# A change to a kernel

A Trainium2 kernel in raw Bass. Each change is traced through the code before it is run; then its result is given, and at the end why.

## The inputs

From the reference program:

~~~python
kernel_name = 'mk_perceiver_d2_seqx_r2_4e9af7'
~~~

The reference program's inputs, by name, type and shape:

~~~text
x: float32 [2, 128, 512]
ctx_1024: float32 [2, 2048, 512]
mask_Bx1xSxS2_ff0: float32 [2, 1, 128, 2048]
L0_xattn_cos: float32 [2048, 32]
L0_xattn_sin: float32 [2048, 32]
L0_xattn_ln_lat_g: float32 [512]
L0_xattn_ln_lat_b: float32 [512]
L0_xattn_ln_ctx_g: float32 [512]
L0_xattn_ln_ctx_b: float32 [512]
L0_xattn_Wq: float32 [512, 1024]
L0_xattn_Wkv: float32 [512, 2048]
L0_xattn_Wo: float32 [1024, 512]
L0_xattn_bo: float32 [512]
L0_attn_wq: float32 [512, 512]
L0_attn_bq: float32 [512]
L0_attn_wk: float32 [512, 512]
L0_attn_bk: float32 [512]
L0_attn_wv: float32 [512, 512]
L0_attn_bv: float32 [512]
L0_attn_wp: float32 [512, 512]
L0_attn_bp: float32 [512]
L0_ffn_weight: float32 [512, 512]
L1_xattn_wo_w: float32 [512, 512]
L1_xattn_wo_b: float32 [512]
L1_attn_query_mat: float32 [512, 16, 64]
L1_attn_key_mat: float32 [512, 16, 64]
L1_attn_value_mat: float32 [512, 16, 64]
L1_attn_linear_m1: float32 [1024, 512]
L1_ffn_W1: float32 [8, 512, 2048]
L1_ffn_b1: float32 [8, 2048]
L1_ffn_W2: float32 [8, 2048, 512]
L1_ffn_b2: float32 [8, 512]
L1_ffn_Wr: float32 [512, 8]
L1_ffn_br: float32 [8]
~~~

## The kernel

This version passes the check below. Parts that the changes do not touch are left out, as marked.

~~~python
from contextlib import ExitStack
import concourse.bass as bass
from concourse import mybir
F32 = mybir.dt.float32
F32R = mybir.dt.float32r
ACT = mybir.ActivationFunctionType
ALU = mybir.AluOpType
AX = mybir.AxisListType
P = 128
NB = 2
D = 512
KD = D // P
# ... lines 13 to 20 left out
NQ = 4
# ... lines 22 to 38 left out
def program(nc, I, out):
    top = ExitStack()
    with top:
# ... lines 42 to 81 left out
        with nc.Block() as block:
            @block.sync
            def _(sp):
                for b in range(NB):
                    sp.dma_start(resid[:, b, :], I["x"][b]).then_inc(consts_in, 16)
                sp.dma_start(ident[:], I["ident"]).then_inc(consts_in, 16)
            @block.vector
            def _(dve):
                dve.memset(ones_row[:], 1.0).then_inc(ones_set, 1)
        cross_attention_rotary(nc, I, locals())
        behind_cross_attention(nc, I, locals())
        stored = sem("stored")
        with nc.Block() as block:
            @block.sync
            def _(sp):
                for b in range(NB):
                    sp.dma_start(out[b], resid[:, b, :]).then_inc(stored, 16)
                sp.wait_ge(stored, 16 * NB)
def behind_cross_attention(nc, I, env):
    sem = env["sem"]
    place = env["place"]
    env["x1_k"] = place("x1_k", [P, 2, S], 141)
    env["x1_mask"] = place("x1_mask", [P, NB, S], 157)
    env["x1_val"] = place("x1_val", [P, 2, NCH, P], 173)
    env["sa1_wq"], env["sa1_wk"] = (place(f"sa1_{n}", [P, KD, 1024], kb) for n, kb in (("wq", 0), ("wk", 16)))
    env["sa1_wv"], env["sa1_wp"] = place("sa1_wv", [P, KD, 1024], 141), place("sa1_wp", [P, 8, D], 157)
    env["sa1_wp_in"] = sem("sa1_wp_in")
    env["w1_raw"], env["w2_raw"] = place("w1_raw", [P, 2, KD, 512], 32), place("w2_raw", [P, 2, 4, D], 48)
    env["w1_in"], env["w2_in"] = ([sem(f"{n}_in{r}") for r in range(2)] for n in ("w1", "w2"))
    env["mo_b2"] = place("mo_b2", [E_MOE, D], 138.5)
    latents(nc, I, env)
def cross_attention_rotary(nc, I, env):
    sem, sb_in, ps_in = env["sem"], env["sb_in"], env["ps_in"]
    resid, ident, ones_row = env["resid"], env["ident"], env["ones_row"]
    normed, normed_T, norm_both = env["normed"], env["normed_T"], env["norm_both"]
    consts_in = env["consts_in"]
    ln_stats, ln_mv, ln_var, ln_std, ln_rstd = (env["ln_" + n] for n in ("stats", "mv", "var", "std", "rstd"))
    ln_s = env["ln_sem"]
    NC = NB * 4
    NT = NC * NQ
    QT = 2 * TOK
    with ExitStack() as st:
# ... lines 124 to 130 stand in the diff
        s = {n: sem("x0_" + n) for n in names}
        s_wq, s_wk = ([s[f"{n}_in{i}"] for i in range(2)] for n in ("wq", "wk"))
        place = env["place"]
        NWB = 7
        wv_raw = place("wv_raw", [P, NWB, 2, 512], 0)
        wv_lo, wv_hi = (place(n, [P, NWB, 2, 512], kb, F32R) for n, kb in (("wv_lo", 0), ("wv_hi", 28)))
        wk_raw = place("wk_raw", [P, 2, KD, 256], 56)
        wk_lo, wk_hi = (place(n, [P, 2, KD, 256], kb, F32R) for n, kb in (("wk_lo", 56), ("wk_hi", 64)))
        ctx_full = place("ctx_full", [P, KD, 512], 72)
        s_lo, s_hi = (place(n, [P, KD, 512], kb, F32R) for n, kb in (("s_lo", 72), ("s_hi", 80)))
        wo = place("x0_wo", [P, 8, D], 72)
        slabs = sb_in(st, "slabs", [P, 88 * 256 + (env["floor"] - env["base"]) // 4])
        ctx_hi = sb_in(st, "ctx_hi", [P, 2, KD, 512], F32R)
        ctx_lo = sb_in(st, "ctx_lo", [P, 2, KD, 512], F32R)
        ctx_raw = sb_in(st, "ctx_raw", [P, 4, D])
        tabs = sb_in(st, "tabs", [P, 2, 512])
        vals = sb_in(st, "vals", [P, 4, H * DH0])
        q_T = sb_in(st, "q_T", [P, NQ, 2, TOK])
        turned = sb_in(st, "turned", [P, 2, 2, 512])
        part = sb_in(st, "part", [P, 2, 512])
        prob = sb_in(st, "prob", [P, 2, 4, 512])
        attn_first = sb_in(st, "attn_T0", [P, 8, P])
        ones = sb_in(st, "ones_col", [P, DH0])
        vecs = sb_in(st, "vecs", [P, 4 * KD])
        lat_g, lat_b = vecs[:, 0:KD], vecs[:, KD:2 * KD]
        ctx_g, ctx_b = vecs[:, 2 * KD:3 * KD], vecs[:, 3 * KD:4 * KD]
        cst = sb_in(st, "cst", [P, 4, 6])
        cmv = sb_in(st, "cmv", [P, 2, 4, 2])
        cva = sb_in(st, "cva", [P, 4])
        csd = sb_in(st, "csd", [P, 4])
        crs = sb_in(st, "crs", [P, 2, 4])
        xst = sb_in(st, "xst", [P, NB, 6])
        xmv = sb_in(st, "xmv", [P, NB, 2])
        xva = sb_in(st, "xva", [P, NB])
        xsd = sb_in(st, "xsd", [P, NB])
        xrs = sb_in(st, "xrs", [P, NB])
        wq = vals[:].rearrange("p c n -> p (c n)").rearrange("p (g k n) -> p g k n", g=NQ, k=KD)
        summed = norm_both[:].rearrange("p a n -> p (a n)").rearrange("p (h t) -> p h t", h=H)
        attn = attn_first[:], ctx_raw[:, 0:2, :].rearrange("p a d -> p (a d)").rearrange("p (k t) -> p k t", k=8)
        den = q_T[:].rearrange("p g a t -> p (g a) t")[:, :, 0:P]
        bo = env["causal"]
        a_of = {"A11": (0, 0, 0), "A12": (0, 1, 0), "A22": (0, 1, 1),
                "S2": (1, 0, 0), "S4": (1, 1, 0), "S3": (1, 0, 1), "S1": (1, 1, 1)}
        w_of = {"B11": 0, "T1": 1, "T2": 2, "T3": 3, "T4": 4, "B21": 5, "B22": 6}
        NWD = 5
        full = {n: ctx_full[:, 2 * kh:2 * kh + 2, 256 * th:256 * th + 256]
                for n, kh, th in (("A11", 0, 0), ("A12", 1, 0), ("A21", 0, 1), ("A22", 1, 1))}
        k_ps = ps_in(st, "k_ps", [P, 2, 512])
        u_ps = ps_in(st, "u_ps", [P, 4, 512])
        o_ps = ps_in(st, "o_ps", [P, 2, 512])
        block = st.enter_context(nc.Block())
        @block.sync
        def _(sp):
            def load_ctx(n):
                if n >= 1:
                    sp.wait_ge(s["ctp"], 4 * n)
                sp.dma_start(ctx_raw[:], I["ctx_rows"][n * 512:(n + 1) * 512, :]
                             .rearrange("(c p) d -> p c d", p=P)).then_inc(s["ctx_in"], 16)
            def load_tab(n):
                if n >= 1:
                    sp.wait_ge(s["rope"], 24 * n)
                c = n % 4
                sp.dma_start(tabs[:], I["rot_tabs"][c * P:(c + 1) * P, :]
                             .rearrange("p (a n) -> p a n", a=2)).then_inc(s["tab_in"], 16)
            def load_wq(g):
                sp.dma_start(wq[:, g, :, :], I["wq_rows"][g * P:(g + 1) * P, :]
                             .rearrange("p (k n) -> p k n", k=KD)).then_inc(s_wq[g // 2], 16)
            def load_wv(i, to):
                sp.dma_start(wv_raw[:, to, :, :], I["wv_rows"][i * P:(i + 1) * P, :]
                             .rearrange("p (k n) -> p k n", k=2)).then_inc(s["wv_in"], 16)
            def load_wk(t):
# ... lines 202 to 209 stand in the diff
                load_wq(g)
            load_wk(0)
            load_wk(1)
            load_tab(0)
            for i, to in ((0, "B11"), (2, "T3"), (3, "B22"), (1, "B21")):
                load_wv(i, w_of[to])
            load_ctx(1)
# ... lines 217 to 228 stand in the diff
            sp.wait_ge(s["bo_added"], NB)
            sp.dma_start(env["causal"][:], I["causal4"]).then_inc(env["small_in"], 16)
            sp.wait_ge(s["v_mm"], 2 * NWB * NC)
            sp.dma_start(wo[:], rows4("wo0")).then_inc(s["wo_in"], 16)
            for n, w in env["sa0_w"].items():
                sp.dma_start(w[:], rows4("sa0_" + n)).then_inc(env["sa0_w_in"], 16)
            sp.wait_ge(s["k_mm"], 2 * NT)
            for n in ("sa0_bias", "sa0_bp", "sa0_bv", "sa0_rc", "sa0_rs"):
                sp.dma_start(env[n][:], I[n]).then_inc(env["sa0_w_in"], 16)
            sp.dma_start(env["sgn_w"][:], rows4("sgn_w")).then_inc(env["sa0_w_in"], 16)
        def stats(dve, n):
            dve.wait_ge(s["ctx_in"], 16 * (n + 1))
            for c in range(4):
                dve.bn_stats(cst[:, c, :], ctx_raw[:, c, :]).then_inc(s["c_step"], 1)
        def spread(dve, n):
            dve.wait_ge(s["c_step"], 13 * n + 4)
            for c in range(4):
                dve.bn_aggr(cmv[:, n % 2, c, :], cst[:, c, :]).then_inc(s["c_step"], 1)
            dve.wait_ge(s["c_step"], 13 * n + 8)
            dve.tensor_scalar(cva[:], cmv[:, n % 2, :, 1], EPS, None, ALU.add).then_inc(s["c_var"], 1)
        def center(dve, n):
            dve.wait_ge(s["c_std"], n + 1)
            dve.reciprocal(crs[:, n % 2, :], csd[:]).then_inc(s["c_step"], 1)
            dve.wait_ge(s["c_step"], 13 * n + 9)
            for c in range(4):
                dve.tensor_scalar(ctx_raw[:, c, :], ctx_raw[:, c, :], cmv[:, n % 2, c, 0:1],
                                  crs[:, n % 2, c:c + 1], ALU.subtract, ALU.mult).then_inc(s["c_step"], 1)
        def root(act, n):
            act.wait_ge(s["c_var"], n + 1)
            act.activation(csd[:], cva[:], ACT.Sqrt).then_inc(s["c_std"], 1)
        @block.vector
        def _(dve):
            def low_v(j):
                dve.wait_ge(s["part_hi"], j + 3 if j else 1)
                dve.wait_ge(s["prepared"], (2, 3, 5, 5, 5)[j])
                dve.tensor_tensor(wv_lo[:, j, :, :], wv_raw[:, j, :, :], wv_hi[:, j, :, :],
                                  ALU.subtract).then_inc(s["part_lo"], 1)
            def low_k(t):
                dve.wait_ge(s["wk_hi"], t + 1)
                dve.tensor_tensor(wk_lo[:, t % 2, :, :], wk_raw[:, t % 2, :, :], wk_hi[:, t % 2, :, :],
                                  ALU.subtract).then_inc(s["wk_lo"], 1)
            def sums(n):
                dve.wait_ge(s["csplit"], 4 * n + 4)
                for m, (dst, a, b, op) in enumerate((("A22", "A21", "A22", ALU.add), ("A21", "A11", "A21", ALU.subtract),
                                                     ("A11", "A22", "A11", ALU.subtract),
                                                     ("A12", "A12", "A11", ALU.subtract))):
                    if m:
                        dve.wait_ge(s["part_sum"], 4 * n + m)
                    dve.tensor_tensor(full[dst], full[a], full[b], op).then_inc(s["part_sum"], 1)
            def low_s(n):
                for u in range(2):
                    dve.wait_ge(s["part_hi"], NWB + 2 * n + u + 1)
                    ks = slice(2 * u, 2 * u + 2)
                    dve.tensor_tensor(s_lo[:, ks, :], ctx_full[:, ks, :], s_hi[:, ks, :],
                                      ALU.subtract).then_inc(s["part_lo"], 1)
            def add_products(n, ip):
# ... lines 285 to 287 left out
                dve.wait_ge(s["v_kept"], 2 * v + 1)
                dve.wait_ge(s["v_mm"], NWB * v + 2)
                dve.tensor_tensor(c12, u_ps[:, 1, :], c11, ALU.add).then_inc(s["v_sum"], 1)
                dve.wait_ge(s["v_mm"], NWB * v + 3)
                dve.wait_ge(s["v_sum"], 5 * v + 1)
                dve.tensor_tensor(c22, u_ps[:, 2, :], c12, ALU.add).then_inc(s["v_sum"], 1)
                dve.wait_ge(s["v_mm"], NWB * v + 4)
                dve.wait_ge(s["v_sum"], 5 * v + 2)
                dve.tensor_tensor(c22, u_ps[:, 3, :], c22, ALU.add).then_inc(s["v_sum"], 1)
                dve.wait_ge(s["v_mm"], NWB * v + 6)
                dve.tensor_tensor(c21, u_ps[:, 2, :], c12, ALU.add).then_inc(s["v_sum"], 1)
                dve.wait_ge(s["v_mm"], NWB * v + 7)
                dve.tensor_tensor(c12, u_ps[:, 3, :], c12, ALU.add).then_inc(s["v_sum"], 1)
# ... lines 301 to 307 left out
                dve.wait_ge(s["k_mm"], 2 * t + 1)
                dve.tensor_tensor(turned[:, r, 0, :], k_ps[:, 0, :], cos, ALU.mult).then_inc(s["rope"], 1)
                dve.tensor_tensor(turned[:, r, 1, :], k_ps[:, 0, :], sin, ALU.mult).then_inc(s["rope"], 1)
            def turn_second(t):
                r = t % 2
                cos, sin = tabs[:, 0, :], tabs[:, 1, :]
                dve.wait_ge(s["k_mm"], 2 * t + 2)
                if t >= 1:
                    dve.wait_ge(s["rope"], 6 * t)
                dve.tensor_tensor(part[:, 0, :], k_ps[:, 1, :], sin, ALU.mult).then_inc(s["rope"], 1)
                dve.tensor_tensor(part[:, 1, :], k_ps[:, 1, :], cos, ALU.mult).then_inc(s["rope"], 1)
                dve.wait_ge(s["rope"], 6 * t + 3)
                dve.tensor_tensor(turned[:, r, 0, :], turned[:, r, 0, :], part[:, 0, :],
                                  ALU.subtract).then_inc(s["rope"], 1)
                dve.wait_ge(s["rope"], 6 * t + 4)
                dve.tensor_tensor(turned[:, r, 1, :], turned[:, r, 1, :], part[:, 1, :],
                                  ALU.add).then_inc(s["rope"], 1)
            def clip(t):
                for i in range(4):
                    dve.wait_ge(s["exped"], 4 * t + i + 1)
                    dve.tensor_scalar(prob[:, t % 2, i, :], prob[:, t % 2, i, :], LO_CLIP, HI_CLIP,
                                      ALU.max, ALU.min).then_inc(s["clipped"], 1)
            def add(b):
                dve.wait_ge(s["y"], b + 1)
                dve.wait_ge(s["bo_added"], b + 1)
                dve.tensor_tensor(resid[:, b, :], k_ps[:, b, :], resid[:, b, :], ALU.add).then_inc(s["added"], 1)
            dve.memset(ones[:], 1.0).then_inc(env["ones_set"], 1)
            dve.wait_ge(consts_in, 48)
            step = Chain(dve, s["x_step"])
            for b in range(NB):
                step(dve.bn_stats(xst[:, b, :], resid[:, b, :]))
            for b in range(NB):
                step(dve.bn_aggr(xmv[:, b, :], xst[:, b, :]))
            dve.tensor_scalar(xva[:], xmv[:, :, 1], 1.0 + EPS, EPS * EPS, ALU.mult, ALU.add).then_inc(s["x_var"], 1)
            dve.wait_ge(s["x_std"], 1)
            step(dve.reciprocal(xrs[:], xsd[:]))
            for b in range(NB):
                dve.tensor_scalar(normed[:, b, :], resid[:, b, :], xmv[:, b, 0:1], xrs[:, b:b + 1],
                                  ALU.subtract, ALU.mult).then_inc(s["x_ln"], 1)
            stats(dve, 0)
# ... lines 348 to 380 stand in the diff
                    dve.wait_ge(s["bo_in"], 16)
                    for b in range(NB):
                        dve.tensor_tensor(resid[:, b, :], resid[:, b, :], bo[:], ALU.add).then_inc(s["bo_added"], 1)
                if t == 18:
                    dve.wait_ge(s["den_out"], 2)
                    for u in range(2):
                        half = den[:, 4 * u:4 * u + 4, :]
                        dve.reciprocal(half, half).then_inc(s["recip"], 1)
                if t == 19:
                    for u in range(2):
                        dve.wait_ge(s["recip"], u + 1)
                        dve.wait_ge(s["o_out"], u + 1)
                        half = attn[0][:, 4 * u:4 * u + 4, :]
                        dve.tensor_tensor(half, half, den[:, 4 * u:4 * u + 4, :], ALU.mult).then_inc(s["normalised"], 1)
            for k in range(8):
                if k % 4 == 0:
                    dve.wait_ge(s["weighed"], NT - 2 if k == 0 else NT)
                cols = slice((k % 4) * P, (k % 4) * P + P)
                dve.wait_ge(s["den_mm"], 2 + k // 4 + 1)
                dve.reciprocal(den[:, k, :], u_ps[:, 2 + k // 4, cols]).then_inc(s["recip"], 1)
                dve.wait_ge(s["recip"], 2 + k + 1)
                dve.tensor_tensor(attn[1][:, k, :], o_ps[:, k // 4, cols], den[:, k, :],
                                  ALU.mult).then_inc(s["normalised"], 1)
                if k == 4:
                    add(0)
                    dve.wait_ge(s["added"], 1)
                    dve.bn_stats(ln_stats[:, 0, :], resid[:, 0, :]).then_inc(ln_s["ln_step"], 1)
                elif k == 5:
                    dve.wait_ge(ln_s["ln_step"], 1)
                    dve.bn_aggr(ln_mv[:, 0, :], ln_stats[:, 0, :]).then_inc(ln_s["ln_step"], 1)
                    dve.wait_ge(ln_s["ln_step"], 2)
                    dve.tensor_scalar(ln_var[:, 0:1], ln_mv[:, 0, 1:2], EPS, None, ALU.add).then_inc(ln_s["var"], 1)
            dve.wait_ge(ln_s["std"], 1)
            dve.reciprocal(ln_rstd[:, 0:1], ln_std[:, 0:1]).then_inc(ln_s["ln_step"], 1)
            dve.wait_ge(ln_s["ln_step"], 3)
            dve.tensor_scalar(normed[:, 0, :], resid[:, 0, :], ln_mv[:, 0, 0:1], ln_rstd[:, 0:1],
                              ALU.subtract, ALU.mult).then_inc(ln_s["ln"], 1)
            add(1)
        @block.scalar
        def _(act):
# ... lines 421 to 426 left out
            def high_k(t):
                act.wait_ge(s_wk[t % 2], 16 * (t // 2 + 1))
                if t >= 2:
                    act.wait_ge(s["k_mm"], 2 * (t - 1))
                act.activation(wk_hi[:, t % 2, :, :], wk_raw[:, t % 2, :, :], ACT.Copy).then_inc(s["wk_hi"], 1)
# ... lines 432 to 436 left out
            def context(n, k, bank):
                i = 4 * n + k
                act.wait_ge(s["ctp"], i + 1)
                if n >= 1:
                    act.wait_ge(s["v_mm"], 2 * NWB * n)
                if n >= 2:
                    act.wait_ge(s["k_mm"], 8 * (n - 1))
                for dst in (ctx_full[:, k, :], ctx_hi[:, n % 2, k, :]):
                    ins = act.activation(dst, u_ps[:, bank, :], ACT.Identity, bias=ctx_b[:, k:k + 1],
                                         scale=ctx_g[:, k:k + 1])
                ins.then_inc(s["cfull"], 1)
            def queries(g):
                act.wait_ge(s["q_mm"], g + 1)
                act.activation(q_T[:, g, :, :], k_ps[:, g % 2, :].rearrange("p (a t) -> p a t", a=2), ACT.Copy,
                               scale=0.125).then_inc(s["q_out"], 1)
            def keep_products(n, ip):
                v = 2 * n + ip
                c11 = vals[:, ip, 0:512]
                act.wait_ge(s["v_mm"], NWB * v + 1)
                if n >= 1:
                    act.wait_ge(s["weighed"], 4 * n)
                act.activation(c11, u_ps[:, 0, :], ACT.Copy).then_inc(s["v_kept"], 1)
                act.wait_ge(s["v_sum"], 5 * v + 1)
                act.wait_ge(s["v_mm"], NWB * v + 5)
                act.activation(c11, u_ps[:, 0, :], ACT.Copy).then_inc(s["v_kept"], 1)
            def exponent(t):
                for i in range(4):
                    act.wait_ge(s["score"], 4 * t + i + 1)
                    if t >= 2:
                        act.wait_ge(s["weighed"], t - 1)
                        act.wait_ge(s["summed"], 4 * (t - 1))
                    act.activation(prob[:, t % 2, i, :], u_ps[:, i, :], ACT.Exp).then_inc(s["exped"], 1)
            act.wait_ge(s["x_var"], 1)
            act.activation(xsd[:], xva[:], ACT.Sqrt).then_inc(s["x_std"], 1)
            act.wait_ge(s["vecs_in"], 16)
            for k in range(KD):
                act.wait_ge(s["xT"], k // 2 + 1)
                act.activation(normed_T[:, k, :], k_ps[:, k // 2, (k % 2) * TOK:(k % 2 + 1) * TOK], ACT.Identity,
                               bias=lat_b[:, k:k + 1], scale=lat_g[:, k:k + 1]).then_inc(s["xT_out"], 1)
            root(act, 0)
            queries(0)
            for k in range(KD):
                context(0, k, k)
# ... lines 480 to 489 stand in the diff
                    for k in range(KD):
# ... lines 491 to 497 stand in the diff
                        high_v(w)
                if t < NT and r == 0:
                    high_s(n)
                if t == 18:
                    for u in range(2):
                        act.wait_ge(s["weighed"], 16)
                        act.activation(attn[0][:, 4 * u:4 * u + 4, :],
                                       o_ps[:, u, :].rearrange("p (a t) -> p a t", a=4),
                                       ACT.Copy).then_inc(s["o_out"], 1)
                    for u in range(2):
                        act.wait_ge(s["den_mm"], u + 1)
                        act.activation(den[:, 4 * u:4 * u + 4, :], u_ps[:, 2 + u, :].rearrange("p (a t) -> p a t", a=4),
                                       ACT.Copy).then_inc(s["den_out"], 1)
                if t < NT and r == 2:
                    keep_products(n, 1)
                if t >= 1:
                    exponent(t - 1)
                if t < NT and r == 1:
                    keep_products(n, 0)
            act.wait_ge(ln_s["var"], 1)
            act.activation(ln_std[:, 0:1], ln_var[:, 0:1], ACT.Sqrt).then_inc(ln_s["std"], 1)
            act.wait_ge(ln_s["T"], 1)
            act.activation(normed_T[:, :, 0:P], u_ps[:, 0, :].rearrange("p (k t) -> p k t", k=KD),
                           ACT.Copy).then_inc(ln_s["T_out"], 1)
        @block.gpsimd
        def _(pool):
            def split(n, k):
                i = 4 * n + k
                pool.wait_ge(s["cfull"], i + 1)
                pool.tensor_tensor(ctx_lo[:, n % 2, k, :], ctx_full[:, k, :], ctx_hi[:, n % 2, k, :],
                                   ALU.subtract).then_inc(s["csplit"], 1)
            def add_up(t):
                n, g = t // 4, t % 4
                to = summed[:, 4 * g:4 * g + 4, :]
                pool.wait_ge(s["clipped"], 4 * t + 4)
                if t == 16:
                    pool.wait_ge(s["den_mm"], 2)
                for j in range(4 if t < NT - 1 else 2):
                    src = prob[:, t % 2, :, j * P:(j + 1) * P]
# ... lines 537 to 561 left out
            for t in range(NT + 1):
                n, r = t // 4, t % 4
                ahead = t < NT and n + 1 < NC
# ... lines 565 to 586 left out
        def _(pe):
# ... lines 588 to 596 left out
            def queries(g):
                pe.wait_ge(s_wq[g // 2], 32)
                if g < 2:
                    pe.wait_ge(s["xT_out"], KD)
                else:
                    pe.wait_ge(s["q_out"], g - 1)
                for a in range(2):
                    for k in range(KD):
                        ins = pe.matmul(k_ps[:, g % 2, a * TOK:(a + 1) * TOK], wq[:, g, k, a * P:(a + 1) * P],
                                        normed_T[:, k, :], start=(k == 0), stop=(k == KD - 1))
                ins.then_inc(s["q_mm"], 1)
            def product(n, ip, a, w, bank, start, stop):
                src, kh, th = a_of[a]
                rows = slice(256 * th + ip * P, 256 * th + ip * P + P)
                for kk in range(2):
                    k = 2 * kh + kk
                    hi, lo = ((ctx_hi[:, n % 2, k, rows], ctx_lo[:, n % 2, k, rows]),
                              (s_hi[:, k, rows], s_lo[:, k, rows]))[src]
                    for part_a, part_b in ((hi, wv_hi), (hi, wv_lo), (lo, wv_hi)):
                        ins = pe.matmul(u_ps[:, bank, :], part_a, part_b[:, w_of[w], kk, :],
                                        start=(start and kk == 0 and part_a is hi and part_b is wv_hi),
                                        stop=(stop and kk == 1 and part_a is lo), skip_group_check=True)
                ins.then_inc(s["v_mm"], 1)
            def values(n, ip):
                v = 2 * n + ip
                if ip == 1:
                    pe.wait_ge(s["v_sum"], 5 * v)
                    pe.wait_ge(s["v_kept"], 2 * v)
                for bank, (a, w) in enumerate((("A11", "B11"), ("S2", "T2"), ("S3", "T3"), ("S1", "T1"))):
                    if ip == 0:
                        pe.wait_ge(s["exped"], 16 * n + bank + 1)
                    if n == 0 and ip == 0:
                        pe.wait_ge(s["part_lo"], (1, 3, 4, 4)[bank])
                    if bank == 1:
                        pe.wait_ge(s["part_lo"], NWD + 2 * n + 2)
                    if v == 9 and bank >= 2:
                        pe.wait_ge(s["den_out"], bank - 1)
                    product(n, ip, a, w, bank, True, True)
                pe.wait_ge(s["v_kept"], 2 * v + 1)
                pe.wait_ge(s["prepared"], 7)
                product(n, ip, "A12", "B21", 0, False, True)
                pe.wait_ge(s["v_sum"], 5 * v + 2)
                product(n, ip, "A22", "T4", 2, False, True)
                pe.wait_ge(s["v_sum"], 5 * v + 3)
                product(n, ip, "S4", "B22", 3, False, True)
# ... lines 642 to 648 stand in the diff
                        pe.wait_ge(s["q_out"], 4)
                if t >= 1:
                    pe.wait_ge(s["rope"], 6 * (t - 1) + 2 * a + 2)
                for k in range(KD):
                    ins = split_matmul(pe, k_ps[:, a, :], wk_hi[:, t % 2, k, a * P:(a + 1) * P],
                                       wk_lo[:, t % 2, k, a * P:(a + 1) * P], ctx_hi[:, n % 2, k, :],
                                       ctx_lo[:, n % 2, k, :], k == 0, k == KD - 1)
                ins.then_inc(s["k_mm"], 1)
            def scores(t):
                n, g = t // 4, t % 4
                b = n // 4
                pe.wait_ge(s["rope"], 6 * t + 6)
                if t == 0:
                    pe.wait_ge(s["cfull"], KD)
                else:
                    pe.wait_ge(s["exped"], 4 * t)
                if t % 4 == 1:
                    pe.wait_ge(s["v_sum"], 10 * (n + 1))
                    pe.wait_ge(s["v_kept"], 4 * (n + 1))
                if t % 4 == 2 and n + 1 < NC:
                    pe.wait_ge(s["cfull"], 4 * (n + 1) + 4)
                for j in range(4):
                    cols = slice(j * P, (j + 1) * P)
                    for a in range(2):
                        for i in range(4):
                            rows = slice(32 * i, 32 * i + 32)
                            ins = pe.matmul(u_ps[:, i, cols], turned[rows, t % 2, a, cols],
                                            q_T[rows, g, a, b * P:(b + 1) * P], start=(a == 0), stop=(a == 1))
                            if j == 3 and a == 1:
                                ins.then_inc(s["score"], 1)
            def weigh(t):
                n, g = t // 4, t % 4
                c = n % 4
                pe.wait_ge(s["clipped"], 4 * t + 4)
                if g == 0:
                    pe.wait_ge(s["v_sum"], 10 * (n + 1))
                    pe.wait_ge(s["v_kept"], 4 * (n + 1))
                if t == 16:
                    pe.wait_ge(s["o_out"], 2)
                for j in range(4):
# ... lines 689 to 696 left out
            def denominators(b):
                by_pair = summed.rearrange("p (a r) t -> p a r t", r=2)
                for u in range(2):
                    pe.wait_ge(s["summed"], 64 if b == 0 else 4 * (NT - 2) if u == 0 else 4 * (NT - 1) + 2)
# ... lines 701 to 704 left out
                    if rest:
                        for j in (2, 3):
                            for i in range(4):
                                r, col = i % 2, (2 + i // 2) * P
                                ins = pe.matmul(u_ps[64 * r:64 * r + 64, 3, col:col + P], ones[:],
                                                prob[:, (NT - 1) % 2, i, j * P:(j + 1) * P], start=False,
# ... lines 711 to 730 left out
            queries(0)
            for k in range(KD):
                transposes(0, k, k)
            queries(1)
            queries(2)
            queries(3)
            for t in range(NT + 1):
                n, r = t // 4, t % 4
                if t < NT:
                    if r == 3 and n + 1 < NC:
# ... lines 741 to 743 left out
                    if t == 18:
                        pe.wait_ge(s["v_sum"], 5 * 9)
# ... lines 746 to 753 left out
                if t < NT and r == 1:
                    values(n, 0)
            pe.wait_ge(s["rope"], 6 * NT)
# ... lines 757 to 759 left out
            weigh(NT - 1)
            pe.wait_ge(s["exped"], 4 * NT)
# ... lines 762 to 768 left out
def latents(nc, I, env):
    sem, ps_in, place = env["sem"], env["ps_in"], env["place"]
    resid, ident, ones_row, normed, normed_T = (env[n] for n in ("resid", "ident", "ones_row", "normed", "normed_T"))
    ln_stats, ln_mv, ln_var, ln_std, ln_rstd = (env["ln_" + n] for n in ("stats", "mv", "var", "std", "rstd"))
# ... lines 773 to 783 left out
    x = {n: sem("x1_" + n) for n in
         ("score", "gate", "masked", "top", "exped", "pT", "act_out", "dve_out", "pv", "den", "spread",
# ... lines 786 to 801 left out
    wr, br, b1, before = (env["mo_small"][n] for n in ("wr", "br", "b1", "before"))
# ... lines 803 to 812 left out
    with ExitStack() as st:
# ... lines 814 to 882 left out
        def _(sp):
            def load_keys(n):
                if n >= 2:
                    sp.wait_ge(x["score"], 4 * (4 * (n - 2) + 4))
                sp.dma_start(k_raw[:, n % 2, :], I["ctx_T"][n * P:(n + 1) * P, :]).then_inc(s_k[n % 2], 16)
            def load_values(n):
                if n >= 2:
                    sp.wait_ge(x["pv"], 4 * (n - 2) + 4)
                sp.dma_start(val[:, n % 2, :, :], I["ctx_heads"][n * P:(n + 1) * P, :]
                             .rearrange("p (c n) -> p c n", c=NCH)).then_inc(s_v[n % 2], 16)
            rows = lambda n: I[n].rearrange("(k p) n -> p k n", p=P)
            for n in range(2):
                load_keys(n)
                sp.dma_start(mask[:, n, :], I["mask"][n]).then_inc(s_m[n], 16)
# ... lines 897 to 900 left out
            sp.dma_start(wo_row[:], I["wo1_row"]).then_inc(w_in, 16)
            sp.dma_start(env["mo_b2"][:], I["b2"]).then_inc(env["small_in"], 16)
# ... lines 903 to 915 left out
            for U in range(2):
                for raw, name, got in ((env["w1_raw"], "w1", env["w1_in"]), (env["w2_raw"], "w2", env["w2_in"])):
                    sp.dma_start(raw[:, U, :, :], I[name][U * P:(U + 1) * P, :]
                                 .rearrange("p (k n) -> p k n", k=4)).then_inc(got[U], 16)
            def load(e, j):
                U = e * NU + j
                sp.wait_ge(mo["w1_lo"], U - 1)
                sp.dma_start(w1_raw[:, j % 2, :, :], I["w1"][bass.ds(U * P, P), :]
                             .rearrange("p (k n) -> p k n", k=KD)).then_inc(s1[j % 2], 16)
                sp.wait_ge(mo["w2_lo"], U - 1)
                sp.dma_start(w2_raw[:, j % 2, :, :], I["w2"][bass.ds(U * P, P), :]
# ... lines 927 to 934 left out
        def _(pool):
# ... lines 936 to 949 left out
            for b in range(NB):
                for n in (1, 3):
# ... lines 952 to 954 left out
                    part_of = sc1[:, b, n * D:(n + 1) * D].rearrange("p (h t) -> p h t", h=4)
                    pool.tensor_tensor(part_of, part_of, rden1[:, b, 4 * n:4 * n + 4].unsqueeze(2)
                                       .broadcast_to([P, 4, P]), ALU.mult).then_inc(a1["scaled_pool"], 1)
        @block.tensor
        def _(pe):
# ... lines 960 to 1022 left out
            def signs(j, b, ks):
                pe.wait_ge(s["T_out"], j + 1)
                pe.wait_ge(s["signed"], 1)
                for part_of in (sg_hi, sg_lo):
                    if part_of is sg_lo:
                        pe.wait_ge(s["sg_lo"], b + 1)
                    for k in ks:
                        ins = pe.matmul(bk[b][:, 1, :], part_of[b][:, k, :], sgn_r[:, k, :],
                                        start=(k == 0 and part_of is sg_hi), stop=(k == KD - 1 and part_of is sg_lo))
# ... lines 1032 to 1089 left out
            def widen(n):
                pe.wait_ge(x["spread"], n + 1)
# ... lines 1092 to 1323 left out
            with pe.Fori(0, E // 2 - 1) as i:
                for half in range(2):
                    expert(i * 2 + half + 1, 1 - half)
            expert(E - 1, 1, last=True)
        @block.scalar
        def _(act):
# ... lines 1330 to 1358 left out
            def exp(i):
                n, half, a = i // 8, i % 8 // 4, i % 4
                if i % 8 == 0:
                    act.wait_ge(x["top"], n + 1)
                    if n >= 2:
                        act.wait_ge(x["spread"], n - 1)
                cut = x_sc[:, n % 2, a, half * (S // 2):(half + 1) * (S // 2)]
                act.activation(cut, cut, ACT.Exp, bias=x_neg[:, n % 2, a:a + 1],
                               accum_out=x_den[:, n % 2, half, a:a + 1]).then_inc(x["exped"], 1)
# ... lines 1368 to 1397 left out
            def high_norm1(b):
                act.wait_ge(s["T_out"], 7 + b)
                half = slice(b * P, (b + 1) * P)
                act.activation(n_hi[:, :, half], normed_T[:, :, half], ACT.Copy).then_inc(a1["n_hi"], 1)
# ... lines 1402 to 1516 left out
        def _(dve):
# ... lines 1518 to 1608 left out
            def denominators(n):
# ... lines 1610 to 1617 left out
                dve.tensor_copy(x_wide[:, o, :].rearrange("p (a d) -> p a d", a=4),
                                x_rden[:, o, :].unsqueeze(2).broadcast_to([P, 4, DHS])).then_inc(x["spread"], 1)
            def normalise(n):
                b, g = n // 4, n % 4
                half = x_T[:, g, b * P:(b + 1) * P]
                dve.wait_ge(x["wide_out"], n + 1)
                dve.tensor_tensor(half, half, o_ps[:, n % 2, 0:P], ALU.mult).then_inc(x["normed"], 1)
# ... lines 1625 to 1633 left out
            def scaled1(b, n):
                dve.wait_ge(a1["exped"], 16 * b + 4 * n + 4)
                dve.reciprocal(rden1[:, b, 4 * n:4 * n + 4], den1[:, b, 4 * n:4 * n + 4]).then_inc(a1["recip"], 1)
                if n % 2 == 0:
                    dve.wait_ge(a1["recip"], 4 * b + n + 1)
                    part_of = sc1[:, b, n * D:(n + 1) * D].rearrange("p (h t) -> p h t", h=4)
                    dve.tensor_tensor(part_of, part_of, rden1[:, b, 4 * n:4 * n + 4].unsqueeze(2)
# ... lines 1641 to 1651 left out
            def low_norm1(b):
                dve.wait_ge(a1["n_hi"], b + 1)
                half = slice(b * P, (b + 1) * P)
                dve.tensor_tensor(n_lo[:, :, half], normed_T[:, :, half], n_hi[:, :, half],
# ... lines 1656 to 1703 left out
            def low_x(b):
                dve.wait_ge(mo["x_hi"], b + 1)
                part_of = slice(b * P, (b + 1) * P)
                dve.tensor_tensor(x_lo[:, :, part_of], bk[1][:, 2 + b, :].rearrange("p (k t) -> p k t", k=KD),
                                  x_hi[:, :, part_of], ALU.subtract).then_inc(mo["x_lo"], 1)
# ... lines 1709 to 1866 left out
            with dve.Fori(0, E // 2 - 1) as i:
                for half in range(2):
                    e = i * 2 + half
                    for j in range(NU):
                        unit(e + 1, j)
                        if j == 0:
                            combine(e, half)
# ... lines 1874 to 1878 left out
def kernel(**inputs):
# ... lines 1880 to 1889 left out
    wq, wk = quads(halves(x["L0_xattn_Wq"])), quads(halves(x["L0_xattn_Wkv"][:, :1024]))
    wv = x["L0_xattn_Wkv"][:, 1024:].reshape(2, 2, 128, 2, 512).transpose(3, 0, 2, 1, 4).reshape(4 * 128, 1024)
    tab = lambda a: np.tile(a.T.reshape(32, 4, 512).transpose(1, 0, 2), (1, 4, 1)).reshape(4 * 128, 512)
    def twice(row):
        a = np.zeros((128, row.size), np.float32)
        a[0] = a[32] = row
        return a
    theta = 1.0 / np.float32(10000.0) ** (np.float32(2.0) * np.arange(16, dtype=np.float32) / np.float32(32))
    angle = np.arange(128, dtype=np.float32)[:, None] * theta[None, :].astype(np.float32)
    rope = np.cos(angle).astype(np.float32), np.sin(angle).astype(np.float32)
    arrays = {
        "x": x["x"], "ident": np.eye(128, dtype=np.float32), "vecs": vecs, "wq_rows": wq,
        "rot_tabs": np.concatenate([tab(x["L0_xattn_cos"]), tab(x["L0_xattn_sin"])], axis=1),
        "ctx_rows": x["ctx_1024"].reshape(4096, 512),
        "wk_rows": wk, "wv_rows": wv, "wo0": x["L0_xattn_Wo"],
        "bo0": np.tile(x["L0_xattn_bo"], (128, 1)),
        "causal4": np.tile(np.where(np.tril(np.ones((128, 128), bool)), 0, MASKED).astype(np.float32), (1, 4)),
        "sa0_wq": x["L0_attn_wq"].T, "sa0_wk": x["L0_attn_wk"].T, "sa0_wv": x["L0_attn_wv"].T,
        "sa0_wp": x["L0_attn_wp"].T,
        "sa0_bias": twice(np.concatenate([x["L0_attn_bq"], x["L0_attn_bk"]])),
        "sa0_bp": np.tile(x["L0_attn_bp"], (128, 1)), "sa0_bv": x["L0_attn_bv"].reshape(4, 128).T,
        "sa0_rc": np.tile(rope[0], (1, 32)), "sa0_rs": np.tile(rope[1], (1, 32)),
        "sgn_w": x["L0_ffn_weight"].T,
        "mask": x["mask_Bx1xSxS2_ff0"].reshape(2, 128, 2048),
        "ctx_T": x["ctx_1024"].transpose(0, 2, 1).reshape(1024, 2048),
        "ctx_heads": x["ctx_1024"].reshape(2, 16, 128, 4, 128).transpose(0, 3, 2, 1, 4).reshape(1024, 2048),
        "wo1": x["L1_xattn_wo_w"].T, "wo1_row": x["L1_xattn_wo_b"][None],
        "sa1_wq": x["L1_attn_query_mat"].reshape(512, 1024), "sa1_wk": x["L1_attn_key_mat"].reshape(512, 1024),
        "sa1_wv": x["L1_attn_value_mat"].reshape(512, 1024), "sa1_wp": x["L1_attn_linear_m1"],
        "w1": x["L1_ffn_W1"].reshape(8, 4, 128, 4, 512).transpose(0, 3, 2, 1, 4).reshape(4096, 2048),
        "w2": x["L1_ffn_W2"].reshape(8, 4, 4, 128, 512).transpose(0, 1, 3, 2, 4).reshape(4096, 2048),
        "b1": x["L1_ffn_b1"].reshape(128, 128).T, "b2": x["L1_ffn_b2"],
        "wr": x["L1_ffn_Wr"].reshape(4, 128, 8).transpose(1, 0, 2), "br": x["L1_ffn_br"][None],
        "before": np.tile(np.tril(np.ones((8, 8), np.float32), -1).reshape(1, 64), (128, 1)),
    }
    nc = bacc.Bacc("TRN2", target_bir_lowering=False, num_devices=1)
    aps, named = {}, {}
    for name, a in arrays.items():
        a = np.ascontiguousarray(a)
# ... lines 1929 to 1934 stand in the diff
~~~

## The check

Each version is built for the chip and then run in the instruction-level simulator with its race detector on. The run must end, and the outputs must be finite and agree with the reference within bounds. A version can fail by a data race, a semaphore race, a deadlock, NaN or inf, wrong values, a read of memory that it has not written, or a refusal by the build. The simulator fills memory that was never written with NaN and refuses most reads of bytes that still belong to an earlier tile.

## Change 1, to the kernel above

~~~diff
--- before.py
+++ after.py
@@ -124,7 +124,7 @@
         names = ("vecs_in", "wq_in0", "wq_in1", "ctx_in", "tab_in", "wv_in", "wk_in0", "wk_in1", "wo_in",
                  "x_step", "x_var", "x_std", "x_ln", "xT", "xT_out", "q_mm", "q_out",
                  "c_step", "c_var", "c_std", "ctp", "cfull", "csplit", "part_sum", "part_hi", "part_lo",
-                 "wk_hi", "wk_lo", "v_mm", "v_kept", "v_sum",
+                 "wk_hi", "wk_lo", "wk_kept", "v_mm", "v_kept", "v_sum",
                  "k_mm", "rope", "score", "exped", "clipped",
                  "summed", "weighed", "o_out", "den_mm", "den_out", "recip", "normalised", "y", "added", "bo_in",
                  "bo_added", "rounded", "prepared")
@@ -202,8 +202,20 @@
                 g = t % 4
                 if t >= 2:
                     sp.wait_ge(s["k_mm"], 2 * (t - 1))
-                sp.dma_start(wk_raw[:, t % 2, :, :], I["wk_rows"][g * P:(g + 1) * P, :]
-                             .rearrange("p (k n) -> p k n", k=KD)).then_inc(s_wk[t % 2], 16)
+                    if t != 3:
+                        sp.wait_ge(s["wk_kept"], 64 if t == 2 else 128)
+                if t < 4:
+                    sp.dma_start(wk_raw[:, t % 2, :, :], I["wk_rows"][g * P:(g + 1) * P, :]
+                                 .rearrange("p (k n) -> p k n", k=KD)).then_inc(s_wk[t % 2], 16)
+                    return
+                for half, part_of in ((0, wk_hi), (1024, wk_lo)):
+                    sp.dma_start(part_of[:, t % 2, :, :].bitcast(F32), I["wk_parts"][g * P:(g + 1) * P, half:half + 1024]
+                                 .rearrange("p (k n) -> p k n", k=KD)).then_inc(s_wk[t % 2], 16)
+            def keep_wk(t):
+                sp.wait_ge(s["wk_lo"], t + 1)
+                for half, part_of in ((0, wk_hi), (1024, wk_lo)):
+                    sp.dma_start(I["wk_parts"][t * P:(t + 1) * P, half:half + 1024].rearrange("p (k n) -> p k n", k=KD),
+                                 part_of[:, t % 2, :, :].bitcast(F32)).then_inc(s["wk_kept"], 16)
             sp.dma_start(vecs[:], I["vecs"]).then_inc(s["vecs_in"], 16)
             load_ctx(0)
             for g in range(NQ):
@@ -217,12 +229,16 @@
             sp.dma_start(bo[:], I["bo0"]).then_inc(s["bo_in"], 16)
             for name, t_in in env["mo_small"].items():
                 sp.dma_start(t_in[:], I[name]).then_inc(env["small_in"], 16)
+            keep_wk(0)
+            keep_wk(1)
             for t in range(1, NT):
                 n, r = t // 4, t % 4
+                if r == 0:
+                    load_tab(n)
                 if t + 1 < NT:
                     load_wk(t + 1)
-                if r == 0:
-                    load_tab(n)
+                if t < 3:
+                    keep_wk(t + 1)
                 if r == 3 and n + 2 < NC:
                     load_ctx(n + 2)
             rows4 = lambda n: I[n].rearrange("(k p) n -> p k n", p=P)
@@ -348,33 +364,34 @@
             spread(dve, 0)
             center(dve, 0)
             low_k(0)
+            low_k(1)
             for t in range(NT + 1):
                 n, r = t // 4, t % 4
                 if t < NT:
-                    if r == 0:
-                        sums(n)
+                    if t in (1, 2):
+                        low_k(t + 1)
                     if r == 2 and n + 1 < NC:
                         center(dve, n + 1)
-                    if t + 1 < NT:
-                        low_k(t + 1)
                     turn_first(t)
                     if r == 2:
                         add_products(n, 1)
                     turn_second(t)
-                    if r == 3 and n + 2 < NC:
-                        stats(dve, n + 2)
+                    if t == 0:
+                        sums(0)
+                    if r == 3 and n + 1 < NC:
+                        sums(n + 1)
+                    if r == 0:
+                        if t == 0:
+                            for j in range(NWD):
+                                low_v(j)
+                        low_s(n)
+                        if n + 1 < NC:
+                            stats(dve, n + 1)
                 if t >= 1:
                     clip(t - 1)
                 if t < NT:
-                    if t == 0:
-                        for j in range(NWD):
-                            low_v(j)
-                    if r == 0:
-                        low_s(n)
-                        if t == 0:
-                            stats(dve, 1)
-                        if n + 1 < NC:
-                            spread(dve, n + 1)
+                    if r == 0 and n + 1 < NC:
+                        spread(dve, n + 1)
                     if r == 1:
                         add_products(n, 0)
                 if t == 11:
@@ -480,10 +497,11 @@
             queries(1)
             high_k(0)
             queries(2)
+            high_k(1)
             high_v("B11")
             high_v("B21")
+            queries(3)
             high_v("B22")
-            queries(3)
             for t in range(NT + 1):
                 n, r = t // 4, t % 4
                 if t < NT and r == 3 and n + 1 < NC:
@@ -491,7 +509,7 @@
                         context(n + 1, k, k)
                 if t < NT and r == 2 and n + 1 < NC:
                     root(act, n + 1)
-                if t + 1 < NT:
+                if t in (1, 2):
                     high_k(t + 1)
                 if t == 0:
                     for w in ("T1", "T2", "T3", "T4"):
@@ -642,7 +660,10 @@
             def project(t, a):
                 n = t // 4
                 if a == 0:
-                    pe.wait_ge(s["wk_lo"], t + 1)
+                    if t < 4:
+                        pe.wait_ge(s["wk_lo"], t + 1)
+                    else:
+                        pe.wait_ge(s_wk[t % 2], 32 * (t // 2))
                     if t % 4 == 0:
                         pe.wait_ge(s["csplit"], 4 * n + 4)
                     if t == 0:
@@ -1929,6 +1950,7 @@
         named["in_" + name] = a
         aps[name] = nc.dram_tensor("in_" + name, a.shape, mybir.dt.from_np(a.dtype), kind="ExternalInput").ap()
     out = nc.dram_tensor("out_x", (2, 128, 512), F32, kind="ExternalOutput").ap()
+    aps["wk_parts"] = nc.dram_tensor("wk_parts", (4 * 128, 2048), F32, kind="Internal").ap()
     program(nc, aps, out)
     r = run_bass_kernel_spmd(nc, [named], core_ids=[0])
     return r.results[0]["out_x"]
~~~

### Trace

1. Hunks in order.
 - Names: adds semaphore `wk_kept`.
 - `load_wk`: t<4 loads raw. t>=4 loads `wk_hi` and `wk_lo` from DRAM `wk_parts`, two DMAs of 16 on `s_wk[t % 2]`. New waits on `wk_kept`, and new `keep_wk`.
 - Sync loop: `keep_wk(0)`, `keep_wk(1)` before it, `keep_wk(2)`, `keep_wk(3)` in it; `load_tab` now precedes `load_wk`.
 - Vector: `low_k` only for 0..3; `sums`, `low_s`, `stats` move; `spread` stays after `clip`.
 - Scalar: `high_k(1)` before the loop, `high_k(2)`, `high_k(3)` at t=1, 2; `queries(3)` before `high_v("B22")`.
 - Tensor: `project` waits `wk_lo` for t<4, otherwise `s_wk`.
 - Host: Internal DRAM tensor, 512 x 2048 fp32.

2. Counts on `s_wk`. Slot 0: t=0 gives 16, t=2 gives 32, t=4 gives 64, t=6 gives 96. `32 * (t // 2)` is 64 at t=4 and 96 at t=6. Slot 1: t=1 gives 16, t=3 gives 32, t=5 gives 64, and the wait is 64. The last, t=31: 32 + 14*32 = 480 and 32*15 = 480. Two DMAs share one semaphore in flight; the Trainium skill's DMA page warns that only the full total tells that data landed. Each wait asks for the full total, and the next pair on that slot waits `k_mm >= 2*(t-1)`, which follows the projection that waited. No later increment can fill the count.

3. `wk_kept`. `keep_wk(0)` and `keep_wk(1)` give 4*16 = 64; `load_wk(2)` waits 64 before `keep_wk(2)` is issued, so nothing else can meet that wait. Tiles 2 and 3 bring 128, and `load_wk(4)` waits 128. Could `load_wk(3)`, which has no such wait, overwrite slot 1 under `keep_wk(1)`? The 64 already covers it on the same sequencer. Every `wk_parts` row is written before `load_wk(4)` reads row block 0. The t=4 total also covers the reads of both slots.

4. Bytes. `wk_raw` and `wk_lo` share 56 to 64 KiB and `wk_hi` is at 64 KiB. `keep_wk(t)` waits `wk_lo >= t + 1`; `low_k` waits `wk_hi`, so both parts are complete. `high_k(2)` writes `wk_hi` slot 0 after `s_wk[0] >= 32`, which follows `wk_kept >= 64`, and after `k_mm >= 2`. `high_k(3)` has the same chain with slot 1 and `k_mm >= 4`. In DRAM, hi has columns 0:1024 and lo 1024:2048, in `keep_wk` and `load_wk` alike, with the same (k n) split, and g = t % 4 matches the stored t. The values agree.

5. Legality. The DMA page says a float32r destination casts, which only GpSimd DMAs may do. Both new forms use `.bitcast(F32)` against F32 DRAM, so they are plain copies. The stored bits were rounded when written as F32R and return unchanged. Whether the builder traces F32R rounding through a DMA is not printed. Each run is 4*256*4 = 4 KiB per partition, 128 descriptors over 16 engines, far below 65,535.

6. Start-up progress. Sync stops at `keep_wk(0)` for `wk_lo` 1, then 2. Vector issues `low_k(0)`, `low_k(1)` before its loop; Scalar reaches `high_k(1)` after `queries(2)`, which needs `q_mm` 3. Tensor's `queries(2)` needs `q_out` 1. `wk_raw` 0 and 1, the wq tiles and context 0 were issued earlier. At t=0 Vector now runs the turns before `sums(0)`; `project(0)` needs `wk_lo` 1, `csplit` 4, `q_out` 4, none of which comes from `sums`. `queries(3)` moving ahead of `high_v("B22")` only frees `q_out` 4 sooner. Scalar's `high_s(0)` precedes `high_k(2)`; `sums(0)` has run by then.

7. Tiles 2 and 3. Sync t=1: `load_wk(2)` needs `k_mm` 2, then `keep_wk(2)` needs `wk_lo` 3. Vector t=1 opens with `low_k(2)`, needing `high_k(2)` at Scalar t=1. At t=2 Scalar runs `root(1)`, needing `c_var` 2 from `spread(1)` at Vector t=0, then `high_k(3)`. Vector waits in `low_k(3)` before `center(1)`, and nothing behind it is needed. This closes.

8. `load_tab(1)` now precedes `load_wk(5)` and waits `rope >= 24`, tiles 0 to 3. Tile 3 needs only `wk_lo` 4, so there is no circle. `project(5)` waits `rope >= 26` anyway.

9. Moved `stats`. `c_step` order remains stats, spread, center with 13 per chunk: `stats(1)` 4, `spread(1)` to 13+8, `center(1)` at 13+9. `stats(2)` at t=4 waits `ctx_in` 48, from `load_ctx(2)` at Sync t=3, which needs `ctp` 8 and `k_mm` 6. Neither needs `clip(3)`, now behind it. The last is `stats(7)` at t=24, and t=28 issues none. `cst` was read by the previous `spread`, which its own wait at 13n+8 covers.

10. Moved `sums(n + 1)`, at r == 3. At t=3 it waits `csplit >= 8`, ahead of `clip(2)`. `context(1)` is at the top of Scalar t=3 and needs `ctp` and `v_mm >= 14`; chunk 0's products need `add_products(0, 1)`, issued at Vector t=2. `scores(2)` waits `cfull` 8, behind the transposes, not before. Could the pool hold `split(1, k)` behind `add_up(2)`, which waits `clipped >= 12`? Then Vector in `sums(1)` and the pool would wait on each other. The pool's loop order is left out; the printed lines do not show such an order.

11. `ctx_full` at that point: `sums(1)` rewrites it in place after `csplit` 8, so the splits have read it. The old sums in `s_lo` were last read by the 14 products, covered by `v_mm >= 14` in `context`. `s_hi` at 80 KiB is not touched by `sums`. The last is `sums(7)` at t=27; t=31 has none. `high_s(n)` and `low_s(n)` stay at r == 0: at t=4 Scalar runs `high_s(1)` before `exponent(3)`, so `low_s(1)` ahead of `clip(3)` is served.

12. Weighing. Counts, byte ownership and the DRAM round trip agree. The riskiest new access is the reload into slot 0 at t=4, closed by `k_mm >= 6`, `wk_kept >= 128` and the total 64 in `project`. What is left open is the pool's unseen order against `sums(n + 1)`, which could only give a hang, and the builder's view of F32R bits written by DMA. The forecast is that the version passes.

Verdict before the run: it passes the check (chance of passing: 72 in 100).

### Result

The version passed the check. It also gave the right result on a Trainium2 chip.

## Why change 1 passed

A near version failed with a semaphore race:

~~~text
SemaphoreRace: SP (I-128) waits for semaphore $139 x0_wk_kept >= 32, which can be met by SP (I-121) (incremented it to 16), SP (I-122) (incremented it to 32) and also by SP (I-124) (incremented it to 48), SP (I-125) (incremented it to 64): on hardware the wait may pass after either.
~~~

From that version to this one:

~~~diff
--- before.py
+++ after.py
@@ -203,5 +203,6 @@
                 if t >= 2:
                     sp.wait_ge(s["k_mm"], 2 * (t - 1))
-                    sp.wait_ge(s["wk_kept"], 32 * min(t - 1, 4))
+                    if t != 3:
+                        sp.wait_ge(s["wk_kept"], 64 if t == 2 else 128)
                 if t < 4:
                     sp.dma_start(wk_raw[:, t % 2, :, :], I["wk_rows"][g * P:(g + 1) * P, :]
~~~

The rule, from the message: a wait must not be reachable by different increments whose order nothing fixes. The sync queue issues `keep_wk(0)` and `keep_wk(1)` before its loop, so four stores of 16 each are in flight on `wk_kept`. The near version let `load_wk(2)` wait for 32. Its message says that I-121 and I-122 could meet that wait, or I-124 and I-125, likely the stores of tiles 0 and 1. A pass could then mean that tile 0's stores were not yet complete. The Trainium skill's DMA page gives the same ground: two DMAs in flight on one semaphore fill each other's count, and only the full total tells that the data has landed.

This version waits `64 if t == 2 else 128` and skips t == 3. At t = 2 exactly 64 has been issued, and `keep_wk(2)` comes only after that wait. At t = 3 the 64 already covers slot 1. At t = 4 all eight stores make 128, so each `wk_parts` row is complete before it is read back. The near formula would also have waited for 64 and 96 with more stores in flight; the message stops at the first wait.

On the reload side, `project` waits for `32 * (t // 2)`, the full total of its slot: 64 at t = 4 and 480 at t = 31.

The trace in hindsight. The forecast was right. Step 3 decided it: 64 is all that is issued before `load_wk(2)`, `keep_wk(2)` follows that wait, and 128 is the total of eight stores. Step 2 did the same for `s_wk`. Two doubts were left open. Step 10 rested on the left-out pool loop, asking whether `split(1, k)` could sit behind `add_up(2)` while the vector queue waits in `sums(1)`; the run that ended shows no such circle. Step 5 left open how the builder takes F32R operands filled by a bitcast DMA; the build accepted them, and the chip run gave the right result.

To carry over. When a change stores or loads several tiles through DMAs that share one semaphore, list the DMAs issued before each wait and check that the wait asks for their whole sum, with the next one issued only after it, or that each increment it does not count is ordered after the wait or after those it counts.
